# A change to a kernel

A Trainium2 kernel in Tile for eight cores. Each change is traced through the code before it is run; then its result is given, and at the end why.

## The inputs

From the reference program:

~~~python
kernel_name = 'mk_perceiver_d1_seqx_r4_761e1c'
~~~

The reference program's inputs, by name, type and shape, before any split over the cores:

~~~text
x: bfloat16 [2, 256, 256]
ctx_1024: bfloat16 [2, 4096, 256]
L0_xattn_w_q: bfloat16 [256, 256]
L0_xattn_w_kv: bfloat16 [256, 32]
L0_xattn_w_concat: bfloat16 [256, 256]
L0_attn_W_qkv: bfloat16 [256, 3072]
L0_attn_b_qkv: bfloat16 [3072]
L0_attn_W_out: bfloat16 [1024, 256]
L0_attn_b_out: bfloat16 [256]
L0_ffn_gate_w: bfloat16 [16, 256]
L0_ffn_gate_bias: bfloat16 [16]
L0_ffn_Wg: bfloat16 [16, 128, 256]
L0_ffn_Wu: bfloat16 [16, 128, 256]
L0_ffn_Wd: bfloat16 [16, 256, 128]
L0_ffn_Ws_g: bfloat16 [256, 256]
L0_ffn_Ws_u: bfloat16 [256, 256]
L0_ffn_Ws_d: bfloat16 [256, 256]
~~~

## The kernel

This version passes the check below.

~~~python
import concourse.bass as bass
import concourse.tile as tile
from concourse import mybir
from concourse.masks import make_identity
BF = mybir.dt.bfloat16
F32 = mybir.dt.float32
ACT = mybir.ActivationFunctionType
ALU = mybir.AluOpType
AX = mybir.AxisListType
ET = mybir.EngineType
ALL = [list(range(8))]
R8 = ("core_a", "core_b", "hbm")
R4 = ("core_b", "hbm")
def input_shard_spec():
    return {
        "x": ("core_a", R4, None),
        "ctx_1024": ("core_a", R4, None),
        "L0_ffn_Wg": (R8, None, None),
        "L0_ffn_Wu": (R8, None, None),
        "L0_ffn_Wd": (R8, None, None),
        "L0_ffn_Ws_g": (R8, None),
        "L0_ffn_Ws_u": (R8, None),
        "L0_ffn_Ws_d": (R8, None),
    }
VW = 17
WG, WU, WD, WSG, WSU, WSD, WTOT = 0, 512, 1024, 1536, 1600, 1664, 1728
def kernel(tc, ins, outs):
    nc = tc.nc
    V, S, G, T, SP = nc.vector, nc.scalar, nc.gpsimd, nc.tensor, nc.sync
    mm = T.matmul
    with (
        tc.sbuf_pool(name="c", bufs=1) as cp,
        tc.sbuf_pool(name="w", bufs=3) as wp,
        tc.psum_pool(name="ps", bufs=1) as pp,
        tc.manual_schedule(engines={ET.PE, ET.Activation, ET.DVE, ET.Pool, ET.SP}),
    ):
        tiles = {}
        def tl(shape, dt, name):
            if name not in tiles:
                tiles[name] = cp.tile(shape, dt, name=name)
            return tiles[name]
        def bk(bank, name, dt=F32, n=1):
            return pp.tile([128, (512 if dt == F32 else 1024) * n], dt, offset=2048 * bank, name=name)
        x_in = tl([64, 256], BF, "x_in")
        ctx = tl([128, 8, 256], BF, "ctx")
        wq = tl([128, 2, 256], BF, "wq")
        wkv = tl([128, 2, 32], BF, "wkv")
        csrc = ins["ctx_1024"][0].rearrange("(p c) d -> p c d", c=8)
        SP.dma_start(out=x_in[:], in_=ins["x"][0])
        S.dma_start(out=ctx[:, 0:2, :], in_=csrc[:, 0:2, :])
        SP.dma_start(out=wkv[:], in_=ins["L0_xattn_w_kv"].rearrange("(c p) n -> p c n", p=128))
        S.dma_start(out=ctx[:, 2:4, :], in_=csrc[:, 2:4, :])
        SP.dma_start(out=wq[:], in_=ins["L0_xattn_w_q"].rearrange("(c p) n -> p c n", p=128))
        SP.dma_start(out=ctx[:, 4:8, :], in_=csrc[:, 4:8, :])
        wnat = tl([128, 3, 2, 256], BF, "wnat")
        wdn = tl([128, 2, 2, 128], BF, "wdn")
        wsn = tl([32, 3, 256], BF, "wsn")
        SP.dma_start(out=wnat[:, 0], in_=ins["L0_ffn_Wg"].rearrange("e i h -> i e h"))
        SP.dma_start(out=wnat[:, 1], in_=ins["L0_ffn_Wu"].rearrange("e i h -> i e h"))
        for e in range(2):
            SP.dma_start(out=wdn[:, e], in_=ins["L0_ffn_Wd"][e].rearrange("(c p) i -> p c i", p=128))
        for n, nm in enumerate(("g", "u", "d")):
            SP.dma_start(out=wsn[:, n], in_=ins["L0_ffn_Ws_" + nm][:, :])
        wqkv = tl([128, 2, 3072], BF, "wqkv")
        wqs = ins["L0_attn_W_qkv"].rearrange("(c p) n -> p c n", p=128)
        wc = tl([128, 2, 256], BF, "wc")
        wout = tl([128, 8, 256], BF, "wout")
        def kw(par, J):
            return (J // 2) * 4 + par * 2 + J % 2
        def late_loads():
            SP.dma_start(out=wqkv[:, :, 1024:2048], in_=wqs[:, :, 1024:2048])
            for hf in range(2):
                SP.dma_start(out=wc[64 * hf:64 * hf + 64], in_=ins["L0_xattn_w_concat"][128 * hf:128 * hf + 128].rearrange("(t p) n -> p t n", t=2))
            for s_ in range(2):
                for a_ in range(2):
                    SP.dma_start(out=wout[64 * s_:64 * s_ + 64, 4 * a_:4 * a_ + 4, :], in_=ins["L0_attn_W_out"].rearrange("(m s a d) n -> s a d m n", s=2, a=2, d=64)[s_, a_])
            SP.dma_start(out=wqkv[:, :, 0:1024], in_=wqs[:, :, 0:1024])
            SP.dma_start(out=wqkv[:, :, 2048:3072], in_=wqs[:, :, 2048:3072])
        bq = tl([128, 8], BF, "bq")
        bv = tl([128, 8], BF, "bv")
        bo = tl([1, 256], BF, "bo")
        gw = tl([16, 256], BF, "gw")
        gb = tl([1, 16], BF, "gb")
        bqkv = ins["L0_attn_b_qkv"]
        with nc.allow_non_contiguous_dma(reason="small bias"):
            SP.dma_start(out=bq[:], in_=bqkv[0:1024].rearrange("(k p) -> p k", p=128))
            for s_ in range(2):
                for a_ in range(2):
                    SP.dma_start(out=bv[64 * s_:64 * s_ + 64, 4 * a_:4 * a_ + 4], in_=bqkv[2048:3072].rearrange("(m s a d) -> s a d m", s=2, a=2, d=64)[s_, a_])
        SP.dma_start(out=bo[:], in_=ins["L0_attn_b_out"].rearrange("(o n) -> o n", o=1))
        SP.dma_start(out=gw[:], in_=ins["L0_ffn_gate_w"][:, :])
        SP.dma_start(out=gb[:], in_=ins["L0_ffn_gate_bias"].rearrange("(o n) -> o n", o=1))
        zer = tl([128, 512], BF, "zer")
        V.memset(zer[:], 0.0)
        mhalf = tl([128, 64], F32, "mhalf")
        ident = tl([128, 128], BF, "ident")
        make_identity(nc, ident[:])
        G.memset(mhalf[:], -0.5)
        mask = tl([64, 4], BF, "mask")
        G.memset(mask[:], 1.0)
        G.affine_select(out=mask[:], in_=mask[:], compare_op=ALU.is_ge, fill=0.0, base=0, pattern=[[-16, 4]], channel_multiplier=1)
        G.affine_select(out=mask[:], in_=mask[:], compare_op=ALU.is_ge, fill=0.0, base=15, pattern=[[16, 4]], channel_multiplier=-1)
        pay = tl([128, 1024 + 8 * VW], BF, "pay")
        PA = 256 + 8 * VW
        Qbd = tl([128, 2, 4, 128], BF, "Qbd")
        two_ones, two_qs = 1.0019378662109375, -3.7617454528808594
        V.memset(Qbd[64:128].rearrange("p a b c -> p (a b c)").bitcast(F32), two_qs)
        V.memset(pay[64:128, 0:256].bitcast(F32), two_ones)
        V.memset(pay[64:128, PA:PA + 768].bitcast(F32), two_ones)
        def kcol(ch):
            return ch * 128 if ch < 2 else PA + (ch - 2) * 128
        pv = pay[:, 256:PA].rearrange("p (c v) -> p c v", v=VW)
        G.memset(pv[:, :, 16:17], 1.0)
        onesm = tl([128, 128], BF, "onesm")
        G.memset(onesm[:], 1.0 / 256)
        ones1 = tl([1, 64], BF, "ones1")
        G.memset(ones1[:], 1.0)
        vs = tl([128, 2, 16, 65], BF, "vs")
        G.memset(vs[:, :, :, 64:65], 1.0)
        idx = tl([64, 16], F32, "idx")
        G.iota(idx[:], pattern=[[1, 16]], base=0, channel_multiplier=0, allow_small_or_imprecise_dtypes=True)
        m60 = tl([128, 1], F32, "m60")
        G.memset(m60[:], -60.0)
        tinyx = tl([1, 8, VW], BF, "tinyx")
        G.memset(tinyx[:], 0.0)
        G.memset(tinyx[:, :, 16:17], 1e-37)
        tinys = tl([128, 4, 65], BF, "tinys")
        G.memset(tinys[:], 0.0)
        G.memset(tinys[:, :, 64:65], 1e-37)
        ones128 = tl([128, 128], BF, "ones128")
        G.memset(ones128[:], 1.0)
        onesb = tl([1, 128], BF, "onesb")
        G.memset(onesb[:], 1.0)
        g8 = tl([64, 8], F32, "g8")
        G.memset(g8[:], -1e30)
        def pe_warm(dst, n):
            for _ in range(n):
                mm(dst, lhsT=zer[:, 0:128], rhs=zer[:, 0:dst.shape[-1]], start=True, stop=True, skip_group_check=True)
        wz = bk(4, "wz")
        pe_warm(wz[:, 0:512], 6)
        st = tl([64, 6], F32, "st")
        mv = tl([64, 2], F32, "mv")
        V.bn_stats(out=st[:], in_=x_in[:])
        V.bn_aggr(out=mv[:], in_=st[:])
        ve = tl([64, 1], F32, "ve")
        V.tensor_scalar(out=ve[:], in0=mv[:, 1:2], scalar1=1e-5, scalar2=None, op0=ALU.add)
        rs = tl([64, 1], F32, "rs")
        G.tensor_tensor(out=rs[:], in0=ve[:], in1=mhalf[0:64, 0:1], op=ALU.pow)
        xn = tl([64, 256], BF, "xn")
        V.tensor_scalar(out=xn[:], in0=x_in[:], scalar1=mv[:, 0:1], scalar2=rs[:], op0=ALU.subtract, op1=ALU.mult)
        wk8 = tl([128, 2, 4, 16], BF, "wk8")
        V.tensor_copy(wk8[:], wkv[:, :, 0:16].rearrange("p c (o d) -> p c o d", o=1).to_broadcast([128, 2, 4, 16]))
        ctxT = tl([128, 2, 1024], BF, "ctxT")
        def ctx_T(p, eng, bank):
            ps = bk(bank, f"cps{p}", BF)
            for k in range(2):
                for c in range(2):
                    T.transpose(ps[:, (c * 2 + k) * 128:(c * 2 + k + 1) * 128], ctx[:, 2 * p + k, c * 128:(c + 1) * 128], ident[:])
            eng(ctxT[:, :, p * 256:(p + 1) * 256], ps[:, 0:512].rearrange("p (c k) -> p c k", c=2))
        def ctx_K(p, eng, bank):
            ps = bk(bank, f"kps{p}")
            for c in range(2):
                mm(ps[0:64, 0:256], lhsT=wk8[:, c].rearrange("p a b -> p (a b)"), rhs=ctxT[:, c, p * 256:(p + 1) * 256], start=(c == 0), stop=(c == 1))
            eng(pay[0:64, kcol(2 * p):kcol(2 * p) + 256], ps[0:64, 0:256])
        vps_ = [None]
        def ctx_V(p):
            for ch in (2 * p, 2 * p + 1):
                for c in range(2):
                    mm(vps_[0][:, ch * 16:(ch + 1) * 16], lhsT=ctxT[:, c, ch * 128:(ch + 1) * 128], rhs=wkv[:, c, 16:32], start=(ch == 0 and c == 0), stop=(c == 1), skip_group_check=True)
        ctx_T(0, S.copy, 0)
        pe_warm(wz[:, 0:256], 1)
        ctx_T(1, S.copy, 1)
        tps = bk(5, "tps1", BF)
        for c in range(2):
            T.transpose(tps[:, c * 64:(c + 1) * 64], xn[:, c * 128:(c + 1) * 128], ident[0:64, 0:64])
        xnT = tl([128, 2, 64], BF, "xnT")
        V.tensor_copy(xnT[:].rearrange("p c f -> p (c f)"), tps[:, 0:128])
        pe_warm(wz[:, 0:256], 1)
        qps = bk(6, "qps")
        for ht in range(4):
            for c in range(2):
                mm(qps[0:64, ht * 64:(ht + 1) * 64], lhsT=wq[:, c, ht * 64:(ht + 1) * 64], rhs=xnT[:, c, :], start=(c == 0), stop=(c == 1))
        ctx_K(0, S.copy, 7)
        for hf in range(2):
            V.tensor_tensor(
                out=Qbd[0:64, hf],
                in0=qps[0:64, hf * 128:(hf + 1) * 128].rearrange("p (o q) -> p o q", o=1).to_broadcast([64, 4, 128]),
                in1=mask[:].rearrange("p (b o) -> p b o", o=1).to_broadcast([64, 4, 128]), op=ALU.mult,
            )
        ko = [tl([128, PA], BF, f"koa{j}") for j in range(3)], [tl([128, 768], BF, f"kob{j}") for j in range(3)]
        for j in range(3):
            G.memset(ko[1][j][64:128, :].bitcast(F32), two_ones)
        order = [(0, c) for c in range(8)] + [(j, c) for j in (1, 2, 3) for c in range(2)] + [(j, c) for j in (1, 2, 3) for c in range(2, 8)]
        ops_ = [None]
        NIT = 32
        def kt(i, n=128):
            s_, ch = order[i]
            return pay[0:n, kcol(ch):kcol(ch) + 128] if s_ == 0 else (ko[0][s_ - 1][0:n, ch * 128:(ch + 1) * 128] if ch < 2 else ko[1][s_ - 1][0:n, (ch - 2) * 128:(ch - 1) * 128])
        def vt(i):
            s_, ch = order[i]
            return pv[:, ch, :] if s_ == 0 else ko[0][s_ - 1][:, 256 + ch * VW:256 + (ch + 1) * VW]
        sps, Pt = {}, {}
        units = [[(0, 0), (1, 0)], [(0, 1), (1, 1)]] + [[(c, 0), (c, 1)] for c in range(2, NIT)]
        def do_S(i):
            if i >= NIT:
                pe_warm(bk(6, f"wz{i}"), 2 if i == NIT else 1)
                return
            sps[i] = bk(2 * (i % 2), f"sps{i}", F32, 2)
            for u, (c, hf) in enumerate(units[i]):
                mm(sps[i][:, u * 512:(u + 1) * 512], lhsT=kt(c), rhs=Qbd[:, hf].rearrange("p a b -> p (a b)"), start=True, stop=True)
        def do_exp(i):
            Pt[i] = wp.tile([128, 1024], BF, name=f"P{i}", tag="P", bufs=7)
            S.activation(Pt[i][:], sps[i][:], ACT.Exp, scale=0.25)
        def ops_floor():
            mm(ops_[0][:, 0:8 * VW], lhsT=onesb[:], rhs=tinyx[:].rearrange("p a b -> p (a b)"), start=True, stop=False, skip_group_check=True)
        def do_PV(i):
            for u, (c, hf) in enumerate(units[i]):
                for rb in range(4):
                    j = hf * 4 + rb
                    mm(
                        ops_[0][:, j * VW:(j + 1) * VW], lhsT=Pt[i][:, (u * 4 + rb) * 128:(u * 4 + rb + 1) * 128], rhs=vt(c),
                        start=False, stop=(i == NIT - 1), skip_group_check=True,
                    )
        ctx_K(1, S.copy, 5)
        do_S(0)
        ctx_T(2, V.tensor_copy, 7)
        do_S(1)
        ctx_T(3, V.tensor_copy, 5)
        vps_[0] = bk(4, "vps_")
        ctx_V(0)
        ctx_V(1)
        do_exp(0)
        do_S(2)
        ctx_K(2, V.tensor_copy, 6)
        do_exp(1)
        do_S(3)
        ctx_K(3, V.tensor_copy, 7)
        ctx_V(2)
        ctx_V(3)
        V.tensor_copy(pv[:, :, 0:16], vps_[0][:, 0:128].rearrange("p (k v) -> p k v", v=16))
        ops_[0] = bk(4, "ops")
        tb = [0]
        def pt(name, dt=BF):
            tb[0] ^= 1
            return bk(5 + tb[0], name, dt)
        bg = {}
        def at(i):
            def deco(f):
                bg.setdefault(i, []).append(f)
                return f
            return deco
        every_a = tl([128, 8, PA], BF, "every_a")
        every_b = tl([64, 8, 768], BF, "every_b")
        def gather(dst, src, nm):
            with tc.collective(replica_groups=ALL, shared_outs=[dst], sems=1) as cc:
                n = cc.remote_dma_broadcast_einops(dst, src, remote_sem=cc.sems[0], repeat="R p f -> S p R f")
                cc.wait_inc(cc.sems[0], n, acquire=[dst])
        slots = {}
        @at(0)
        def _():
            with tc.collective(replica_groups=ALL, shared_outs=[every_a[:], every_b[:]], sems=2) as cc:
                n = cc.remote_dma_broadcast_einops(every_a[:], pay[:, 0:PA], remote_sem=cc.sems[0], repeat="R p f -> S p R f")
                m = cc.remote_dma_broadcast_einops(every_b[:], pay[0:64, PA:], remote_sem=cc.sems[1], repeat="R p f -> S p R f")
                G.memset(wqkv[0:1, 0, 1024:1026], 0.0)
                cc.wait_inc(cc.sems[0], n, acquire=[every_a[:]])
                cc.wait_inc(cc.sems[1], m, acquire=[every_b[:]])
            late_loads()
        @at(1)
        def _():
            pid = V.partition_id()
            for j in range(3):
                slots[j] = V.snap((pid // 4) * 4 + (pid + (j + 1)) % 4)
            slots["b"] = V.snap((pid // 4) * 4)
        def take(j, b):
            ev = every_b if b else every_a
            V.tensor_copy((ko[1][j][0:64] if b else ko[0][j][:]).rearrange("p (o f) -> p o f", o=1), ev[:, bass.ds(slots[j], 1), :])
        for j in range(3):
            at(5)(lambda j=j: take(j, 0))
            at(11)(lambda j=j: take(j, 1))
        wt = tl([128, WTOT], BF, "wt")
        wall = tl([128, 8, WTOT], BF, "wall")
        def wtr(m, off):
            ps = pt(f"wps{m}")
            for e in range(2):
                for c in range(2):
                    k = e * 2 + c
                    T.transpose(ps[:, k * 128:(k + 1) * 128], wnat[:, m, e, c * 128:(c + 1) * 128] if m < 2 else wdn[:, e, c, :], ident[:])
            V.tensor_copy(wt[:, off:off + 512], ps[:, 0:512])
        at(6)(lambda: wtr(0, WG))
        at(8)(lambda: wtr(1, WU))
        at(10)(lambda: wtr(2, WD))
        wsT = tl([128, 2, 2, 256], BF, "wsT")
        @at(12)
        def _():
            ps = pt("wps3")
            for n in range(3):
                for c in range(2):
                    k = n * 2 + c
                    T.transpose(ps[:, k * 32:(k + 1) * 32], wsn[:, n, c * 128:(c + 1) * 128], ident[0:32, 0:32])
            V.tensor_copy(wt[:, WSG:WSG + 192], ps[:, 0:192])
            gather(wall[:], wt[:], "w")
            for m, off in ((0, WSG), (1, WSU)):
                for c in range(2):
                    G.tensor_copy(wsT[:, m, c, :].rearrange("p (r f) -> p r f", r=8), wall[:, :, off + c * 32:off + c * 32 + 32])
        wkT = tl([128, 8, 256], BF, "wkT")
        def wk_tr(J):
            ps = pt(f"wk{J}")
            for jj in range(2):
                j = J * 2 + jj
                for c in range(2):
                    T.transpose(ps[:, (jj * 2 + c) * 128:(jj * 2 + c + 1) * 128], wqkv[:, c, 1024 + j * 128:1024 + (j + 1) * 128], ident[:])
            V.tensor_scalar(out=wkT[:, 2 * J:2 * J + 2, :].rearrange("p a b -> p (a b)"), in0=ps[:, 0:512], scalar1=0.125, scalar2=None, op0=ALU.mult)
        for J in range(4):
            at(20 + 2 * J)(lambda J=J: wk_tr(J))
        xc = tl([64, 256], F32, "xc")
        xch = tl([64, 256], BF, "xch")
        xcl = tl([64, 256], BF, "xcl")
        wcc = tl([128, 2, 256], BF, "wcc")
        woutc = tl([128, 8, 256], BF, "woutc")
        boc = tl([1, 256], BF, "boc")
        wmean = tl([128, 10], F32, "wmean")
        bmean = tl([1, 1], F32, "bmean")
        @at(9)
        def _():
            V.tensor_scalar(out=xc[:], in0=x_in[:], scalar1=mv[:, 0:1], scalar2=None, op0=ALU.subtract)
            V.tensor_copy(xch[:], xc[:])
            V.tensor_tensor(out=xcl[:], in0=xc[:], in1=xch[:], op=ALU.subtract)
        bqx = tl([128, 8, 64], BF, "bqx")
        at(15)(lambda: V.tensor_copy(bqx[:], bq[:].rearrange("p (j o) -> p j o", o=1).to_broadcast([128, 8, 64])))
        @at(16)
        def _():
            V.reduce_sum(out=wmean[:, 0:2], in_=wc[:], axis=AX.X)
            V.tensor_scalar(out=wmean[:, 0:2], in0=wmean[:, 0:2], scalar1=1.0 / 256, scalar2=None, op0=ALU.mult)
            for t in range(2):
                V.tensor_scalar(out=wcc[:, t], in0=wc[:, t], scalar1=wmean[:, t:t + 1], scalar2=None, op0=ALU.subtract)
        def wo_mean(k4):
            V.reduce_sum(out=wmean[:, 2 + k4 * 4:6 + k4 * 4], in_=wout[:, 4 * k4:4 * k4 + 4], axis=AX.X)
            V.tensor_scalar(out=wmean[:, 2 + k4 * 4:6 + k4 * 4], in0=wmean[:, 2 + k4 * 4:6 + k4 * 4], scalar1=1.0 / 256, scalar2=None, op0=ALU.mult)
            for k in range(4 * k4, 4 * k4 + 4):
                V.tensor_scalar(out=woutc[:, k], in0=wout[:, k], scalar1=wmean[:, 2 + k:3 + k], scalar2=None, op0=ALU.subtract)
        at(17)(lambda: wo_mean(0))
        at(19)(lambda: wo_mean(1))
        acc = [None]
        gwT = tl([128, 2, 16], F32, "gwT")
        gb5 = tl([64, 16], F32, "gb5")
        id32 = tl([128, 128], F32, "id32")
        ident32 = id32[0:64, 0:64]
        wmb = tl([128, 10], BF, "wmb")
        bmb = tl([1, 1], BF, "bmb")
        cm = tl([64, 1], F32, "cm")
        gwc = tl([16, 256], F32, "gwc")
        gm1 = tl([16, 1], F32, "gm1")
        @at(2)
        def _():
            V.reduce_sum(out=bmean[:], in_=bo[:], axis=AX.X)
            V.tensor_scalar(out=bmean[:], in0=bmean[:], scalar1=1.0 / 256, scalar2=None, op0=ALU.mult)
            V.tensor_scalar(out=boc[:], in0=bo[:], scalar1=bmean[:], scalar2=None, op0=ALU.subtract)
            V.tensor_copy(id32[:], ident[:])
            V.tensor_copy(bmb[:], bmean[:])
            V.reduce_sum(out=gm1[:], in_=gw[:], axis=AX.X)
            V.tensor_scalar(out=gm1[:], in0=gm1[:], scalar1=1.0 / 256, scalar2=None, op0=ALU.mult)
            V.tensor_scalar(out=gwc[:], in0=gw[:], scalar1=gm1[:], scalar2=None, op0=ALU.subtract)
        def acc_start():
            acc[0] = bk(7, "acc")
            a = acc[0]
            for c in range(2):
                mm(a[:, c * 64:(c + 1) * 64], lhsT=xch[:, c * 128:(c + 1) * 128], rhs=ident[0:64, 0:64], start=(c == 0), stop=False, skip_group_check=True)
            for c in range(2):
                mm(a[:, c * 64:(c + 1) * 64], lhsT=xcl[:, c * 128:(c + 1) * 128], rhs=ident[0:64, 0:64], start=False, stop=False, skip_group_check=True)
        def const_c(ks):
            for k in ks:
                for c in range(2):
                    mm(acc[0][:, c * 64:(c + 1) * 64], lhsT=woutc[:, k, c * 128:(c + 1) * 128], rhs=bv[:, k:k + 1].to_broadcast([128, 64]), start=False, stop=False, skip_group_check=True)
        at(23)(lambda: V.tensor_copy(wmb[:], wmean[:]))
        @at(28)
        def _():
            ps = pt("cmp", F32)
            for k in range(8):
                mm(ps[0:64, 0:1], lhsT=bv[:, k:k + 1].to_broadcast([128, 64]), rhs=wmb[:, 2 + k:3 + k], start=(k == 0), stop=False)
            mm(ps[0:64, 0:1], lhsT=ones1[:], rhs=bmb[:], start=False, stop=True)
            V.tensor_scalar(out=cm[:], in0=ps[0:64, 0:1], scalar1=mv[:, 0:1], scalar2=None, op0=ALU.add)
        @at(14)
        def _():
            ps = pt("gwp", F32)
            for c in range(2):
                T.transpose(ps[:, c * 16:(c + 1) * 16], gwc[:, c * 128:(c + 1) * 128], ident32[0:16, 0:16])
            mm(ps[0:64, 32:48], lhsT=ones1[:], rhs=gb[:], start=True, stop=True, skip_group_check=True)
            V.tensor_scalar(out=gwT[:].rearrange("p a b -> p (a b)"), in0=ps[:, 0:32], scalar1=0.5, scalar2=None, op0=ALU.mult)
            V.scalar_tensor_tensor(out=gb5[:], in0=idx[:], scalar=-2.0 ** -22, in1=ps[0:64, 32:48], op0=ALU.mult, op1=ALU.add)
            V.tensor_scalar(out=gb5[:], in0=gb5[:], scalar1=0.5, scalar2=None, op0=ALU.add)
        x1ps_ = [None]
        def x1_start():
            x1ps_[0] = bk(5, "x1ps")
            for c in range(2):
                mm(x1ps_[0][:, c * 64:(c + 1) * 64], lhsT=xch[:, c * 128:(c + 1) * 128], rhs=ident[0:64, 0:64], start=(c == 0), stop=False, skip_group_check=True)
        epsr = tl([1, 64], F32, "epsr")
        one_f = tl([1, 64], F32, "one_f")
        G.memset(epsr[:], 256e-5)
        G.memset(one_f[:], 1.0)
        for i in range(NIT):
            if i > 1:
                do_exp(i)
                do_S(i + 2)
            if i == 3:
                ops_floor()
            for k in ((), (), (), (0, 1), (2, 3), (4, 5))[i] if i < 6 else (i,):
                do_PV(k)
            for f in bg.get(i, ()):
                f()
        x3 = tl([64, 256], BF, "x3")
        okall = tl([128, 8, 8], BF, "okall")
        flag = tl([64, 1], mybir.dt.int32, "flag")
        negones = tl([8, 128], BF, "negones")
        G.memset(negones[:], -1.0)
        def true_max(ssb, Ps):
            mx = tl([128, 8], F32, "mx")
            for b in range(8):
                ps = bk(4 + b % 2, f"tmx{b}")
                for kc_ in range(2):
                    T.transpose(ps[:, kc_ * 128:(kc_ + 1) * 128], ssb[:, kc_, b * 128:(b + 1) * 128], id32[:])
                V.tensor_reduce(out=mx[:, b:b + 1], in_=ps[:, 0:256], op=ALU.max, axis=AX.X)
            mB = bk(0, "mB", F32, 2)
            for b in range(8):
                mm(mB[:, b * 128:(b + 1) * 128], lhsT=mx[:, b:b + 1].to_broadcast([128, 128]), rhs=id32[:], start=True, stop=True)
            for kc_ in range(2):
                V.tensor_tensor(out=ssb[:, kc_, :], in0=ssb[:, kc_, :], in1=mB[:], op=ALU.subtract)
                S.activation(Ps[:, kc_, :], ssb[:, kc_, :], ACT.Exp)
        def slow_cross():
            segs = [(pay[0:64, 0:256], pay[0:64, PA:PA + 768])] + [(ko[0][j][0:64, 0:256], ko[1][j][0:64, :]) for j in range(3)]
            mx4 = tl([128, 8, 4], F32, "mx4")
            for j in range(8):
                hf, rb = divmod(j, 4)
                for g4 in range(4):
                    ps = bk(2 * (g4 % 2), f"mx{j}{g4}", F32, 2)
                    qb = Qbd[0:64, hf, rb, :]
                    sa, sb = segs[g4]
                    for lo, r in ((0, sa), (256, sb[:, 0:256]), (512, sb[:, 256:768])):
                        mm(ps[:, lo:lo + r.shape[-1]], lhsT=qb, rhs=r, start=True, stop=True, skip_group_check=True)
                    V.tensor_reduce(out=mx4[:, j, g4:g4 + 1], in_=ps[:], op=ALU.max, axis=AX.X)
            mxb = tl([128, 8], BF, "mxb")
            V.tensor_reduce(out=mxb[:], in_=mx4[:], op=ALU.max, axis=AX.X)
            mtp = bk(6, "mtp", BF)
            T.transpose(mtp[0:8, 0:128], mxb[:], ident[:])
            mT = tl([8, 128], BF, "mT")
            V.tensor_copy(mT[:], mtp[0:8, 0:128])
            maug = tl([8, 8, 128], BF, "maug")
            V.tensor_tensor(out=maug[:], in0=mT[:].rearrange("p (o q) -> p o q", o=1).to_broadcast([8, 8, 128]), in1=ident[0:8, 0:8].rearrange("p (j o) -> p j o", o=1).to_broadcast([8, 8, 128]), op=ALU.mult)
            mflat = maug[:].rearrange("p a b -> p (a b)")
            ops_[0] = bk(4, "ops2")
            ops_floor()
            for i in range(NIT):
                ps = bk(2 * (i % 2), f"ss{i}", F32, 2)
                for hf in range(2):
                    o = ps[:, hf * 512:(hf + 1) * 512]
                    mm(o, lhsT=kt(i, 64), rhs=Qbd[0:64, hf].rearrange("p a b -> p (a b)"), start=True, stop=False)
                    mm(o, lhsT=negones[:], rhs=mflat[:, hf * 512:(hf + 1) * 512], start=False, stop=True)
                P = wp.tile([128, 1024], BF, name=f"PS{i}", tag="P", bufs=7)
                S.activation(P[:], ps[:], ACT.Exp, scale=0.25)
                for j in range(8):
                    mm(ops_[0][:, j * VW:(j + 1) * VW], lhsT=P[:, j * 128:(j + 1) * 128], rhs=vt(i), start=False, stop=(i == NIT - 1), skip_group_check=True)
        def warm(n):
            for _ in range(n):
                mm(acc[0][:, 450:512], lhsT=zer[:, 0:128], rhs=zer[:, 0:62], start=False, stop=False, skip_group_check=True)
        def tail(slow):
            x1_start()
            x1ps = x1ps_[0]
            acc_start()
            a = acc[0]
            pe_warm(bk(6, "wz6")[:, 0:256], 2)
            o3 = ops_[0][:, 0:8 * VW].rearrange("p (j v) -> p j v", v=VW)
            rdall = tl([128, 16, 1], F32, "rdall")
            rden = rdall[:, 0:8]
            V.reciprocal(rden, o3[:, :, 16:17])
            on = tl([128, 8, 16], BF, "on")
            V.tensor_tensor(out=on[:], in0=o3[:, :, 0:16], in1=rden.to_broadcast([128, 8, 16]), op=ALU.mult)
            ps = bk(6, "otp", BF)
            T.transpose(ps[:, 0:128], on[:].rearrange("p a b -> p (a b)"), ident[:])
            for c in range(2):
                mm(a[:, c * 64:(c + 1) * 64], lhsT=boc[:, c * 128:(c + 1) * 128], rhs=ones1[:], start=False, stop=False, skip_group_check=True)
            warm(8)
            oT = tl([128, 128], BF, "oT")
            V.tensor_copy(oT[:], ps[:, 0:128])
            for c in range(2):
                for t in range(2):
                    mm(x1ps[:, c * 64:(c + 1) * 64], lhsT=wcc[:, t, c * 128:(c + 1) * 128], rhs=oT[:, t * 64:(t + 1) * 64], start=False, stop=(t == 1), skip_group_check=True)
            x1T = tl([128, 2, 64], BF, "x1T")
            V.tensor_copy(x1T[:].rearrange("p a b -> p (a b)"), x1ps[:, 0:128])
            ev2 = tl([128, 8, 128], BF, "ev2")
            gather(ev2[:], x1T[:].rearrange("p a b -> p (a b)"), "x1")
            const_c((0, 1, 2, 3))
            vps = bk(6, "vps")
            mm(vps[0:64, 0:64], lhsT=one_f[:], rhs=epsr[:], start=True, stop=False)
            for c in range(2):
                mm(vps[0:64, 0:64], lhsT=x1T[:, c, :], rhs=x1T[:, c, :], start=False, stop=(c == 1))
            veb = tl([64, 1], F32, "veb")
            gsc = tl([64, 64], F32, "gsc")
            V.scalar_tensor_tensor(out=gsc[:], in0=vps[0:64, 0:64], scalar=1.0 / 256, in1=ident32[:], op0=ALU.mult, op1=ALU.mult, accum_out=veb[:])
            rq = tl([64, 1], F32, "rq")
            G.tensor_tensor(out=rq[:], in0=veb[:], in1=mhalf[0:64, 0:1], op=ALU.pow)
            q2 = bk(4, "q2")
            for j in range(8):
                for c in range(2):
                    mm(q2[:, j * 64:(j + 1) * 64], lhsT=wqkv[:, c, j * 128:(j + 1) * 128], rhs=x1T[:, c, :], start=(c == 0), stop=(c == 1))
            q2s = tl([128, 512], F32, "q2s")
            S.copy(q2s[:], q2[:])
            const_c((4, 5, 6, 7))
            warm(3)
            rBp = bk(5, "rBp")
            mm(rBp[:, 0:64], lhsT=rq[:].to_broadcast([64, 128]), rhs=ident32[:], start=True, stop=True)
            for c in range(2):
                for t in range(2):
                    mm(a[:, c * 64:(c + 1) * 64], lhsT=wcc[:, t, c * 128:(c + 1) * 128], rhs=oT[:, t * 64:(t + 1) * 64], start=False, stop=False, skip_group_check=True)
            xT = tl([128, 2, 4, 64], BF, "xT")
            V.tensor_copy(xT[:].rearrange("p c r f -> p r c f"), ev2[:, bass.ds(slots["b"], 4), :].rearrange("p r (c f) -> p r c f", c=2))
            sqk = tl([128, 2, 4, 64], BF, "sqk")
            G.tensor_tensor(out=sqk[:], in0=xT[:], in1=xT[:], op=ALU.mult)
            QS = tl([128, 8, 64], BF, "QS")
            QR = tl([128, 8, 64], BF, "QR")
            for hf in range(2):
                sl = slice(4 * hf, 4 * hf + 4)
                V.tensor_tensor(out=QR[:, sl], in0=q2s[:, hf * 256:(hf + 1) * 256].rearrange("p (j q) -> p j q", j=4), in1=rBp[:, 0:64].rearrange("p (o q) -> p o q", o=1).to_broadcast([128, 4, 64]), op=ALU.mult)
            for hf in range(2):
                sl = slice(4 * hf, 4 * hf + 4)
                V.tensor_tensor(out=QS[:, sl], in0=QR[:, sl], in1=bqx[:, sl], op=ALU.add)
            def xk(c, kc_):
                return xT[:, c, 2 * kc_:2 * kc_ + 2, :].rearrange("p r f -> p (r f)")
            def v_mm(kc_, half, bank, cs=(0, 1), vp=None):
                if vp is None:
                    vp = bk(bank, f"v{kc_}{half}")
                for c in cs:
                    mm(vp[:], lhsT=xk(c, kc_), rhs=wqkv[:, c, 2048 + half * 512:2048 + (half + 1) * 512], start=(c == 0), stop=(c == 1))
                return vp
            def v_out(vp, kc_, half, act):
                o, i_ = vs[:, kc_, half * 8:(half + 1) * 8, 0:64], vp[:].rearrange("p (h d) -> p h d", d=64)
                if act:
                    S.activation(o, i_, ACT.Copy, scale=rk[:, kc_:kc_ + 1])
                else:
                    V.tensor_scalar(out=o, in0=i_, scalar1=rk[:, kc_:kc_ + 1], scalar2=None, op0=ALU.mult)
            vp00 = v_mm(0, 0, 6)
            vp01 = v_mm(0, 1, 4)
            gps = [[bk(0, "g00"), bk(1, "g01")], [bk(2, "g10"), bk(3, "g11")]]
            Gs = tl([128, 2, 1024], BF, "Gs")
            def g_mm(c):
                for j in range(8):
                    for hp in range(2):
                        mm(
                            gps[c][hp][:, j * 64:(j + 1) * 64],
                            lhsT=wkT[64 * hp:64 * hp + 64, j, c * 128:(c + 1) * 128],
                            rhs=QS[64 * hp:64 * hp + 64, j, :], start=True, stop=True, skip_group_check=True,
                        )
            g_mm(0)
            vkp = a[:, 448:450]
            for kc_ in range(2):
                for c in range(2):
                    mm(vkp[:, kc_:kc_ + 1], lhsT=sqk[:, c, 2 * kc_:2 * kc_ + 2, :].rearrange("p r f -> p (r f)"), rhs=onesm[:, 0:1], start=False, stop=(c == 1), skip_group_check=True)
            g_mm(1)
            vp10 = v_mm(1, 0, 5, (0,))
            vk = tl([128, 2], F32, "vk")
            rk = tl([128, 2], F32, "rk")
            S.copy(Gs[:, 0, 0:512], gps[0][0][:])
            V.tensor_copy(Gs[:, 0, 512:1024], gps[0][1][:])
            V.tensor_scalar(out=vk[:], in0=vkp[:, 0:2], scalar1=1e-5, scalar2=None, op0=ALU.add)
            G.tensor_tensor(out=rk[:], in0=vk[:], in1=mhalf[:, 0:2], op=ALU.pow)
            S.copy(Gs[:, 1, 0:512], gps[1][0][:])
            V.tensor_copy(Gs[:, 1, 512:1024], gps[1][1][:])
            Ps = tl([128, 2, 1024], BF, "Ps")
            ssb = tl([128, 2, 1024], F32, "ssb") if slow else None
            s20 = bk(0, "s20", F32, 2)
            s2 = [[s20[:, 0:512], s20[:, 512:1024]], [bk(2, "s210")[:], bk(3, "s211")[:]]]
            def s_mm(kc_, halves=(0, 1)):
                for c in range(2):
                    for half in halves:
                        mm(s2[kc_][half], lhsT=xk(c, kc_), rhs=Gs[:, c, half * 512:(half + 1) * 512], start=(c == 0), stop=(c == 1))
            def s_out(kc_, src, cs):
                if slow:
                    S.activation(ssb[:, kc_, cs], src, ACT.Copy, scale=rk[:, kc_:kc_ + 1])
                else:
                    S.activation(Ps[:, kc_, cs], src, ACT.Exp, scale=rk[:, kc_:kc_ + 1], bias=m60[:])
            s_mm(0)
            v_out(vp00, 0, 0, False)
            v_out(vp01, 0, 1, False)
            s_out(0, s20[:], slice(0, 1024))
            s_mm(1, (0,))
            v_mm(1, 0, 5, (1,), vp10)
            vp11 = v_mm(1, 1, 6)
            s_mm(1, (1,))
            s_out(1, s2[1][0], slice(0, 512))
            s_out(1, s2[1][1], slice(512, 1024))
            v_out(vp10, 1, 0, False)
            v_out(vp11, 1, 1, False)
            if slow:
                true_max(ssb, Ps)
            o2 = tl([128, 8, 64], BF, "o2")
            rd2 = rdall[:, 8:16].rearrange("p (a j) o -> p a j o", a=2)
            o2T = tl([128, 4, 128], BF, "o2T")
            opt = [bk(0, "op0"), bk(1, "op1")]
            def pv2(aa, kc_):
                for jj in range(4):
                    for par in range(2):
                        col = jj * 65
                        pc = aa * 512 + (par * 4 + jj) * 64
                        mm(opt[aa][64 * par:64 * par + 64, col:col + 65], lhsT=Ps[:, kc_, pc:pc + 64], rhs=vs[:, kc_, 2 * (par * 4 + jj) + aa, :], start=False, stop=(kc_ == 1), skip_group_check=True)
            def o2_out(aa, rec=True):
                opv = opt[aa][:, 0:260].rearrange("p (j v) -> p j v", v=65)
                if rec:
                    V.reciprocal(rd2[:, aa], opv[:, :, 64:65])
                V.tensor_tensor(out=o2[:, 4 * aa:4 * aa + 4, :], in0=opv[:, :, 0:64], in1=rd2[:, aa].to_broadcast([128, 4, 64]), op=ALU.mult)
            def o2_T(aa, eng):
                ps = bk(2 + aa, f"o2t{aa}", BF)
                for J in range(2 * aa, 2 * aa + 2):
                    T.transpose(ps[:, (J % 2) * 128:(J % 2 + 1) * 128], o2[:, 2 * J:2 * J + 2, :].rearrange("p a b -> p (a b)"), ident[:])
                eng(o2T[:, 2 * aa:2 * aa + 2, :].rearrange("p a b -> p (a b)"), ps[:, 0:256])
            def o2_proj(aa):
                for J in range(2 * aa, 2 * aa + 2):
                    for par in range(2):
                        for c in range(2):
                            mm(a[:, c * 64:(c + 1) * 64], lhsT=woutc[:, kw(par, J), c * 128:(c + 1) * 128], rhs=o2T[:, J, par * 64:(par + 1) * 64], start=False, stop=(J == 3 and par == 1), skip_group_check=True)
            rowb = bk(6, "rowb")
            def mean2(Js):
                for J in Js:
                    for par in range(2):
                        mm(rowb[0:64, 256:257], lhsT=o2T[:, J, par * 64:(par + 1) * 64], rhs=wmb[:, 2 + kw(par, J):3 + kw(par, J)], start=False, stop=False, skip_group_check=True)
            def fill(n):
                for _ in range(n):
                    mm(rowb[:, 384:512], lhsT=zer[:, 0:128], rhs=zer[:, 0:128], start=False, stop=False, skip_group_check=True)
            for aa in range(2):
                mm(opt[aa][:, 0:260], lhsT=ones128[:], rhs=tinys[:].rearrange("p a b -> p (a b)"), start=True, stop=False, skip_group_check=True)
                pv2(aa, 0)
            pv2(0, 1)
            o2_out(0)
            mm(rowb[:, 384:512], lhsT=zer[:, 0:128], rhs=zer[:, 0:128], start=True, stop=False, skip_group_check=True)
            fill(3)
            pv2(1, 1)
            o2_T(0, S.copy)
            o2_out(1)
            dsl = tl([1, 1], F32, "dsl")
            S.activation(dsl[:], g8[0:1, 0:1], ACT.Silu)
            fill(3)
            o2_proj(0)
            o2_T(1, V.tensor_copy)
            fill(4)
            o2_proj(1)
            for t in range(2):
                mm(rowb[0:64, 256:257], lhsT=oT[:, t * 64:(t + 1) * 64], rhs=wmb[:, t:t + 1], start=False, stop=False, skip_group_check=True)
            mean2((0, 1, 2, 3))
            if not slow:
                ok1 = tl([128, 16], F32, "ok1")
                ok2 = tl([128, 16], F32, "ok2")
                okb = tl([128, 8], BF, "okb")
                rf = rdall[:].rearrange("p a b -> p (a b)")
                G.tensor_scalar(out=ok1[:], in0=rf, scalar1=1e-34, scalar2=None, op0=ALU.is_ge)
                G.tensor_scalar(out=ok2[:], in0=rf, scalar1=1e29, scalar2=None, op0=ALU.is_le)
                G.tensor_tensor(out=ok1[:], in0=ok1[:], in1=ok2[:], op=ALU.mult)
                G.tensor_tensor(out=okb[:], in0=ok1[:, 0:8], in1=ok1[:, 8:16], op=ALU.mult)
                gather(okall[:], okb[:], "ok")
            x2f = tl([128, 2, 64], F32, "x2f")
            x2b = tl([128, 2, 64], BF, "x2b")
            S.copy(x2b[:].rearrange("p a b -> p (a b)"), a[:, 0:128])
            V.tensor_copy(x2f[:].rearrange("p a b -> p (a b)"), a[:, 0:128])
            gq = [bk(0, "gq0"), bk(1, "gq1")]
            lg = bk(2, "lg")
            var = bk(3, "var")
            mm(var[0:64, 0:64], lhsT=one_f[:], rhs=epsr[:], start=True, stop=False)
            for c in range(2):
                mm(var[0:64, 0:64], lhsT=x2b[:, c, :], rhs=x2b[:, c, :], start=False, stop=(c == 1))
            for c in range(2):
                mm(lg[0:64, 0:16], lhsT=x2f[:, c, :], rhs=gwT[:, c, :], start=(c == 0), stop=(c == 1))
            for c in range(2):
                T.transpose(rowb[0:64, c * 128:(c + 1) * 128], x2f[:, c, :], id32[:])
            fill(3)
            ve2 = tl([64, 1], F32, "ve2")
            V.scalar_tensor_tensor(out=gsc[:], in0=var[0:64, 0:64], scalar=1.0 / 256, in1=ident32[:], op0=ALU.mult, op1=ALU.mult, accum_out=ve2[:])
            r2 = tl([64, 1], F32, "r2")
            G.tensor_tensor(out=r2[:], in0=ve2[:], in1=mhalf[0:64, 0:1], op=ALU.pow)
            th = tl([64, 16], F32, "th")
            S.activation(th[:], lg[0:64, 0:16], ACT.Tanh, scale=r2[:])
            r2B = bk(7, "r2B")
            mm(r2B[:, 0:64], lhsT=r2[:].to_broadcast([64, 128]), rhs=ident32[:], start=True, stop=True)
            if not slow:
                mm(rowb[0:64, 257:321], lhsT=onesm[:, 0:64], rhs=okall[:].rearrange("p a b -> p (a b)"), start=False, stop=True, skip_group_check=True)
                oks = tl([64, 64], BF, "oks")
                okm = tl([64, 1], F32, "okm")
                S.activation(oks[:], rowb[0:64, 257:321], ACT.Copy, accum_out=okm[:])
                G.tensor_scalar(out=flag[:], in0=okm[:], scalar1=32.0 - 1.0 / 512, scalar2=None, op0=ALU.is_lt)
            r2p = tl([64, 1], F32, "r2p")
            G.tensor_scalar(out=r2p[:], in0=r2[:], scalar1=1.0, scalar2=None, op0=ALU.add)
            x2T = tl([128, 2, 64], BF, "x2T")
            V.tensor_tensor(out=x2T[:], in0=x2f[:], in1=r2B[:, 0:64].rearrange("p (o q) -> p o q", o=1).to_broadcast([128, 2, 64]), op=ALU.mult)
            sfc = tl([64, 16], F32, "sfc")
            V.scalar_tensor_tensor(out=sfc[:], in0=th[:], scalar=0.5, in1=gb5[:], op0=ALU.mult, op1=ALU.add)
            s4 = sfc[:].rearrange("p (g e) -> p g e", e=4)
            pr = tl([64, 4, 6], F32, "pr")
            V.tensor_tensor(out=pr[:, :, 0:2], in0=s4[:, :, 0:2], in1=s4[:, :, 2:4], op=ALU.add)
            V.tensor_tensor(out=pr[:, :, 2:5], in0=s4[:, :, 0:3], in1=s4[:, :, 1:4], op=ALU.add)
            V.tensor_tensor(out=pr[:, :, 5:6], in0=s4[:, :, 0:1], in1=s4[:, :, 3:4], op=ALU.add)
            sc = tl([64, 16], F32, "sc")
            V.tensor_scalar(out=sc[:], in0=th[:], scalar1=0.5, scalar2=0.5, op0=ALU.mult, op1=ALU.add)
            V.tensor_reduce(out=g8[:, 0:4], in_=pr[:], op=ALU.max, axis=AX.X)
            gm = tl([64, 8], F32, "gm")
            V.max(out=gm[:], in_=g8[:])
            pen = tl([64, 4], F32, "pen")
            V.tensor_scalar(out=pen[:], in0=g8[:, 0:4], scalar1=gm[:, 1:2], scalar2=-1e30, op0=ALU.is_lt, op1=ALU.mult)
            msk = tl([64, 16], F32, "msk")
            V.tensor_tensor(out=msk[:].rearrange("p (g e) -> p g e", e=4), in0=s4, in1=pen[:].rearrange("p (g o) -> p g o", o=1).to_broadcast([64, 4, 4]), op=ALU.add)
            em = tl([64, 8], F32, "em")
            V.max(out=em[:], in_=msk[:])
            cw = tl([64, 16], F32, "cw")
            sm = tl([64, 1], F32, "sm")
            V.scalar_tensor_tensor(out=cw[:], in0=msk[:], scalar=em[:, 3:4], in1=sc[:], op0=ALU.is_ge, op1=ALU.mult, accum_out=sm[:])
            V.tensor_scalar(out=sm[:], in0=sm[:], scalar1=1e-20, scalar2=None, op0=ALU.add)
            V.reciprocal(sm[:], sm[:])
            cwb = tl([64, 16], BF, "cwb")
            V.tensor_scalar(out=cwb[:], in0=cw[:], scalar1=sm[:], scalar2=2.5, op0=ALU.mult, op1=ALU.mult)
            mean = tl([64, 1], F32, "mean")
            x2s = tl([64, 256], F32, "x2s")
            S.activation(mean[:], rowb[0:64, 256:257], ACT.Identity, bias=cm[:])
            sg = tl([128, 1152], BF, "sg")
            uu = tl([128, 1152], BF, "uu")
            gu = tl([128, 1024], BF, "gu")
            hh = tl([128, 1152], BF, "hh")
            shp = bk(7, "shp")
            uq = [bk(4, "uq0"), bk(5, "uq1")]
            def proj(e):
                for m, off in ((0, WG), (1, WU)):
                    if e < 16:
                        dst = (gq, uq)[m][e // 8][:, (e % 8) * 64:(e % 8 + 1) * 64]
                    else:
                        dst = shp[:, m * 128 + (e - 16) * 64:m * 128 + (e - 15) * 64]
                    for c in range(2):
                        o = off + (e % 2) * 256 + c * 128
                        lt = wall[:, e // 2, o:o + 128] if e < 16 else wsT[:, m, c, (e - 16) * 128:(e - 15) * 128]
                        mm(dst, lhsT=lt, rhs=x2T[:, c, :], start=(c == 0), stop=(c == 1))
            ORD = (0, 2, 1, 3)
            for q4 in ORD:
                for e in range(4 * q4, 4 * q4 + 4):
                    proj(e)
                cs = slice(q4 * 256, (q4 + 1) * 256)
                ls = slice((q4 % 2) * 256, (q4 % 2 + 1) * 256)
                S.activation(sg[:, cs], gq[q4 // 2][:, ls], ACT.Silu)
                S.copy(uu[:, cs], uq[q4 // 2][:, ls])
            cwp = [bk(2, "cwp0"), bk(3, "cwp1")]
            for e in range(16):
                mm(cwp[e // 8][:, (e % 8) * 64:(e % 8 + 1) * 64], lhsT=cwb[:, e:e + 1].to_broadcast([64, 128]), rhs=ident[0:64, 0:64], start=True, stop=True)
            proj(16)
            proj(17)
            S.activation(sg[:, 1024:1152], shp[:, 0:128], ACT.Silu)
            S.copy(uu[:, 1024:1152], shp[:, 128:256])
            S.activation(x2s[:], rowb[0:64, 0:256], ACT.Identity, scale=r2p[:], bias=mean[:])
            yp = bk(0, "yp")
            k = 0
            def down(e):
                nonlocal k
                if e < 16:
                    rt = wall[:, e // 2, WD + (e % 2) * 256:WD + (e % 2) * 256 + 256]
                else:
                    rt = wall[:, :, WSD + (e - 16) * 32:WSD + (e - 16) * 32 + 32]
                for d in range(2):
                    r = rt[:, d * 128:(d + 1) * 128] if e < 16 else rt[:, 4 * d:4 * d + 4]
                    mm(yp[64 * d:64 * d + 64, 0:128], lhsT=hh[:, e * 64:(e + 1) * 64], rhs=r, start=(k == 0), stop=(k == 17), skip_group_check=True)
                k += 1
            def gated(q4):
                cs = slice(q4 * 256, (q4 + 1) * 256)
                V.tensor_tensor(out=gu[:, cs], in0=sg[:, cs], in1=uu[:, cs], op=ALU.mult)
            def weighted(q4):
                cs = slice(q4 * 256, (q4 + 1) * 256)
                V.tensor_tensor(out=hh[:, cs], in0=gu[:, cs], in1=cwp[q4 // 2][:, (q4 % 2) * 256:(q4 % 2 + 1) * 256], op=ALU.mult)
                for e in range(4 * q4, 4 * q4 + 4):
                    down(e)
            for q4 in ORD[:3]:
                gated(q4)
            weighted(ORD[0])
            gated(ORD[3])
            weighted(ORD[1])
            weighted(ORD[2])
            V.tensor_tensor(out=hh[:, 1024:1152], in0=sg[:, 1024:1152], in1=uu[:, 1024:1152], op=ALU.mult)
            down(16)
            down(17)
            weighted(ORD[3])
            if not slow:
                bad = nc.values_load(flag[0:1, 0:1], engines=(ET.PE, ET.Activation, ET.DVE, ET.Pool), min_val=0, max_val=1, skip_runtime_bounds_check_because="a comparison result, 0 or 1")
            for d in range(2):
                V.tensor_tensor(out=x3[:, d * 128:(d + 1) * 128], in0=yp[64 * d:64 * d + 64, 0:128], in1=x2s[:, d * 128:(d + 1) * 128], op=ALU.add)
            return None if slow else bad
        bad = tail(False)
        with tc.If(bad != 0, preferred_fallthrough_block=False):
            slow_cross()
            tail(True)
        fin = tl([64, 8, 256], BF, "fin")
        gather(fin[:], x3[:], "fin")
        SP.dma_start(out=outs[0].rearrange("b (r p) f -> p (b r) f", p=64), in_=fin[:])
~~~

## The check

Each version is built for the chip and then run in the instruction-level simulator with its race detector on. The run must end, and the outputs must be finite and agree with the reference within bounds. A version can fail by a data race, a semaphore race, a deadlock, NaN or inf, wrong values, a read of memory that it has not written, or a refusal by the build. The simulator fills memory that was never written with NaN and refuses most reads of bytes that still belong to an earlier tile. Tile gives a tile its slot at its first write; tiles of one tag take their slots in the order in which the code first writes them, while other ready work may be reordered; a deadlock over slots is found when the kernel is built.

## Change 1, to the kernel above

~~~diff
--- before.py
+++ after.py
@@ -203,9 +203,9 @@
         units = [[(0, 0), (1, 0)], [(0, 1), (1, 1)]] + [[(c, 0), (c, 1)] for c in range(2, NIT)]
         def do_S(i):
             if i >= NIT:
-                pe_warm(bk(6, f"wz{i}"), 2 if i == NIT else 1)
+                pe_warm(bk(7, f"wz{i}"), 1 if i == NIT + 2 else 2)
                 return
-            sps[i] = bk(2 * (i % 2), f"sps{i}", F32, 2)
+            sps[i] = bk(2 * (i % 3), f"sps{i}", F32, 2)
             for u, (c, hf) in enumerate(units[i]):
                 mm(sps[i][:, u * 512:(u + 1) * 512], lhsT=kt(c), rhs=Qbd[:, hf].rearrange("p a b -> p (a b)"), start=True, stop=True)
         def do_exp(i):
@@ -225,24 +225,22 @@
         do_S(0)
         ctx_T(2, V.tensor_copy, 7)
         do_S(1)
-        ctx_T(3, V.tensor_copy, 5)
-        vps_[0] = bk(4, "vps_")
+        ctx_T(3, V.tensor_copy, 4)
+        vps_[0] = bk(6, "vps_")
         ctx_V(0)
         ctx_V(1)
         do_exp(0)
+        ctx_K(2, V.tensor_copy, 7)
         do_S(2)
-        ctx_K(2, V.tensor_copy, 6)
         do_exp(1)
         do_S(3)
         ctx_K(3, V.tensor_copy, 7)
         ctx_V(2)
         ctx_V(3)
         V.tensor_copy(pv[:, :, 0:16], vps_[0][:, 0:128].rearrange("p (k v) -> p k v", v=16))
-        ops_[0] = bk(4, "ops")
-        tb = [0]
+        ops_[0] = bk(6, "ops")
         def pt(name, dt=BF):
-            tb[0] ^= 1
-            return bk(5 + tb[0], name, dt)
+            return bk(7, name, dt)
         bg = {}
         def at(i):
             def deco(f):
@@ -400,7 +398,8 @@
         for i in range(NIT):
             if i > 1:
                 do_exp(i)
-                do_S(i + 2)
+            if i > 0:
+                do_S(i + 3)
             if i == 3:
                 ops_floor()
             for k in ((), (), (), (0, 1), (2, 3), (4, 5))[i] if i < 6 else (i,):
@@ -466,14 +465,14 @@
             x1ps = x1ps_[0]
             acc_start()
             a = acc[0]
-            pe_warm(bk(6, "wz6")[:, 0:256], 2)
+            pe_warm(bk(0, "wz6")[:, 0:256], 2)
             o3 = ops_[0][:, 0:8 * VW].rearrange("p (j v) -> p j v", v=VW)
             rdall = tl([128, 16, 1], F32, "rdall")
             rden = rdall[:, 0:8]
             V.reciprocal(rden, o3[:, :, 16:17])
             on = tl([128, 8, 16], BF, "on")
             V.tensor_tensor(out=on[:], in0=o3[:, :, 0:16], in1=rden.to_broadcast([128, 8, 16]), op=ALU.mult)
-            ps = bk(6, "otp", BF)
+            ps = bk(4, "otp", BF)
             T.transpose(ps[:, 0:128], on[:].rearrange("p a b -> p (a b)"), ident[:])
             for c in range(2):
                 mm(a[:, c * 64:(c + 1) * 64], lhsT=boc[:, c * 128:(c + 1) * 128], rhs=ones1[:], start=False, stop=False, skip_group_check=True)
@@ -643,6 +642,7 @@
             for t in range(2):
                 mm(rowb[0:64, 256:257], lhsT=oT[:, t * 64:(t + 1) * 64], rhs=wmb[:, t:t + 1], start=False, stop=False, skip_group_check=True)
             mean2((0, 1, 2, 3))
+            fill(4)
             if not slow:
                 ok1 = tl([128, 16], F32, "ok1")
                 ok2 = tl([128, 16], F32, "ok2")
@@ -667,7 +667,7 @@
                 mm(lg[0:64, 0:16], lhsT=x2f[:, c, :], rhs=gwT[:, c, :], start=(c == 0), stop=(c == 1))
             for c in range(2):
                 T.transpose(rowb[0:64, c * 128:(c + 1) * 128], x2f[:, c, :], id32[:])
-            fill(3)
+            fill(6)
             ve2 = tl([64, 1], F32, "ve2")
             V.scalar_tensor_tensor(out=gsc[:], in0=var[0:64, 0:64], scalar=1.0 / 256, in1=ident32[:], op0=ALU.mult, op1=ALU.mult, accum_out=ve2[:])
             r2 = tl([64, 1], F32, "r2")
~~~

### Trace

1. The diff, hunk by hunk.
 - `do_S`: the trailing warm tile moves from bank 6 to bank 7 with other counts; `sps` goes from two bank pairs (0-1, 2-3) to three (0-1, 2-3, 4-5).
 - Prologue: `ctx_T(3)` goes from bank 5 to 4, `vps_` from 4 to 6, `ctx_K(2)` from 6 to 7 and ahead of `do_S(2)`, `ops` from 4 to 6; `pt` always takes bank 7.
 - Main loop: `do_S(i + 2)` under `i > 1` becomes `do_S(i + 3)` under `i > 0`.
 - Tail: `wz6` goes from bank 6 to 0, `otp` from 6 to 4.
 - `fill(4)` is added after `mean2`, and `fill(3)` becomes `fill(6)`.

2. Score banks, first trips. `do_S(0)` takes 0-1, `do_S(1)` 2-3, `do_S(2)` 4-5, `do_S(3)` 0-1, `do_S(4)` 2-3. `do_S(3)` is written after `do_exp(0)` and reuses the pair that exp read; the tiles overlap by offset, so the tracked dependence holds the matmul for the exp. `do_S(4)` comes at i=1, after `do_exp(1)` of the prologue. At i=2, `do_exp(2)` precedes `do_S(5)` on 4-5. At i=28, `do_exp(28)` reads pair 28%3=1 and `do_S(31)` reuses pair 1. The rotation is consistent.

3. Is every index issued exactly once? The prologue issues 0 to 3; the loop issues 4 at i=1, then 5 at i=2, up to 31 at i=28. i=29, 30 and 31 give 32, 33 and 34, which take the warm branch on bank 7 with 2, 2 and 1 matmuls. None is skipped or doubled, and each `do_exp(i)` finds `sps[i]`.

4. Prologue banks. Bank 4 holds `wz`, which only warm matmuls write, before `cps3`. Bank 5 holds `tps1`, then `kps1`, each evacuated by a copy, before `do_S(2)`. `do_S(2)` writes 4-5 after the `ctx_T(3)` evacuation of bank 4 and the `ctx_K(1)` evacuation of bank 5. Bank 6 holds `qps`, read by the `Qbd` multiplies before `vps_` is written there. Bank 7 takes `kps0`, `cps2`, `kps2`, `kps3` in turn, each read out by a copy. Code order supplies a reader before each next writer.

5. Are the keys ready for the early scores? `do_S(2)` and `do_S(3)` read chunks 2 and 3, written by `ctx_K(1)`. `do_S(4)` and `do_S(5)` read chunks 4 and 5 from `ctx_K(2)`; `do_S(6)` and `do_S(7)` read 6 and 7 from `ctx_K(3)`. All of these lie in `pay` and precede the loop in code.

6. Keys of the other cores. `order` puts `(1, 0)` at index 8, since eight entries `(0, c)` come first. `units[8]` is `[(8, 0), (8, 1)]`. `kt(8)` has `s_ = 1, ch = 0`, so it returns `ko[0][0][0:128, 0:128]`, the tile `koa0`. Which trip issues `do_S(8)`? With `do_S(i + 3)` it is i=5; formerly it was i=6.

7. Who writes `koa0`? The memset `G.memset(ko[1][j][64:128, :].bitcast(F32), two_ones)` touches only `kob`. The only writer of `koa` is `take(j, 0)`, through `V.tensor_copy` from `every_a`, registered by `at(5)(lambda j=j: take(j, 0))`. So it is placed in trip 5.

8. Order within trip 5. The body runs `do_exp(i)`, then `do_S(i + 3)`, then the PV units, and only last `for f in bg.get(i, ()): f()`. Trip 5 therefore traces the two matmuls of `do_S(8)` with `lhsT=koa0[:, 0:128]` before `take(0, 0)`. Dependences follow code order, so the later copy becomes a write after that read. Nothing makes the matmul wait for the copy; if anything the copy waits for the matmul.

9. Could some earlier line fill `koa0`? The collective at `at(0)` writes `every_a` and `every_b`, not `ko`. No other line of the printed code writes `ko[0]` before trip 5. The `at(5)` line is not among the changed hunks. The read therefore meets bytes that were never written, and the tile has not had a first write when it is read.

10. The same slip occurs a second time. Index 14 is `(1, 2)`, `ko[1][0][0:128, 0:128]`. `do_S(14)` is now in trip 11, ahead of `take(j, 1)` at `at(11)`. Rows 64 to 127 of `kob0` come from the memset, but rows 0 to 63 come only from the take. Under the old distance, 14 fell in trip 12, one trip after the take, and 8 fell in trip 6. The old schedule had no spare trip, so the longer lead uses up exactly that margin.

11. PV side: `do_PV(8)` runs at i=8 and reads `vt(8)` from `koa0` after trip 5. That is in order, but it multiplies probabilities computed from the unwritten keys.

12. `pt` on bank 7 only: `wps0` at 6, `wps1` at 8 and so on are each read by a V op before the next use, so the single bank merely serialises. `cmp` at i=28 is read by V before `wz32` writes bank 7 at i=29. `acc` takes bank 7 in the tail, after the warm tiles.

13. Running sum: `ops_floor` at i=3 starts bank 6, after the `vps_` copy. No other PSUM tile takes bank 6 until the tail, since the warm tiles and `pt` have left it. The accumulation group is undisturbed.

14. Tail: `wz6` on bank 0 follows the last exp on that pair. `otp` on bank 4 follows the exp of index 29 (pair 2). In the slow pass `ops2` also sits in bank 4, but the transpose consumes `on`, made from all the reads of `o3`, so it cannot overtake them. `vps` takes bank 6 after `o3` is read.

15. `fill(4)` and `fill(6)` add zero matmuls into `rowb[:, 384:512]` without a start flag. The Trainium skill (PSUM) says a matmul without `first_mm` adds where the bit is set; the columns are disjoint from 0:321, so the sums, transposes and flag columns keep their values.

16. Weighing: the bank moves hold up. The lookahead of three breaks the producer order at scores 8 and 14. It is certain on every schedule, because code order puts the reader first. Score 8 comes first: the matmul reads `koa0` before any write. NaN spreading through exp would be a consequence of that read, so the forecast is a read of unwritten memory.

Verdict before the run: it reads memory that it has not written, or goes out of bounds (chance of passing: 3 in 100).

### Result

The version read memory that it had not written, or went out of bounds.

~~~text
concourse.bass_interp.WorkerFailure: Worker process crashed during simulation: 1 (exit code 1), 2 (exit code 1), 3 (exit code 1), 4 (exit code 1), 5 (exit code 1), 6 (exit code 1), 7 (exit code 1), 8 (exit code 1)
Worker 1 raised RuntimeError: Attempt to read data for sbuf tensor koa0_236 (id: 45) accessed memory that's uninitialized
(The other workers' errors are in this exception's `raised`, and on stderr.)
~~~

## Trying a fix

Steps 6 to 9 found it: the koa0 named in worker 1's message is the lhsT of do_S(8), traced in trip 5 before take(0, 0). Step 10 gives the same slip for kob0 at trip 11. Both takes must move one trip earlier, keeping the lookahead of three.

~~~diff
--- before.py
+++ after.py
@@ -274,6 +274,6 @@
             V.tensor_copy((ko[1][j][0:64] if b else ko[0][j][:]).rearrange("p (o f) -> p o f", o=1), ev[:, bass.ds(slots[j], 1), :])
         for j in range(3):
-            at(5)(lambda j=j: take(j, 0))
-            at(11)(lambda j=j: take(j, 1))
+            at(4)(lambda j=j: take(j, 0))
+            at(10)(lambda j=j: take(j, 1))
         wt = tl([128, WTOT], BF, "wt")
         wall = tl([128, 8, WTOT], BF, "wall")
~~~

The takes now close trips 4 and 10, so koa0 and kob0 have writers before do_S(8) and do_S(14). The slots are snapped in trip 1 and the gather is announced in trip 0, so both precede the first take. VectorE may wait earlier for the peers, but their sends need nothing from these copies, so no cycle forms. The remaining risk is a hidden fault in the bank moves, which hold up on recount. Chance of passing: 90 in 100.

The patched version passed the check.

The pass confirms that both orders are mended, though moving the `kob0` copies was not tested alone; the patched version was not run on a chip. It cures the fault, keeps the lookahead, and gives up one trip of slack before VectorE meets its waits for the gathers. "Both takes must move" is too strong: by the code, running `bg` before `do_S` would also serve; that was not run. The takes do not "close" trip 10: `wtr(2, WD)` follows them.

## Why change 1 failed

Tracked dependences follow code order, so a reader written before its operand's only writer does not wait for it; the writer waits for the reader. Before the change, `do_S(i + 2)` issued scores 8 and 14 in trips 6 and 12, one after their copies. A chip would be harmed, since the scores of those chunks would be formed from stale SBUF bytes; not run.

The trace in hindsight. Steps 6 to 8 decided it and hold: 5 + 3 = 8 puts score 8 in trip 5, with `take(0, 0)` traced after it. The recount of step 10 agrees: 8 + 6 = 14 is `(1, 2)`, issued in trip 11, formerly trip 12. The `kob0` read was never reached in the failing run, and the patched version has neither fault. Its pass also meets no fault in the bank moves of steps 2, 4, 12 and 14 or the fills of step 15, in the simulator only; what step 14 says of the slow pass is shown only if that run entered `tc.If(bad != 0`, which is not printed. No step rested on left-out lines.

To carry over. When a software pipeline's lookahead is lengthened, recompute for each index the trip that now issues it, and check that the work writing its operand is traced earlier, including the order inside one trip.
